# A change to a kernel

A Trainium2 kernel in raw Bass. Each change is traced through the code before it is run; then its result is given, and at the end why.

## The inputs

From the reference program:

~~~python
kernel_name = 'mk_audio_tower_d2_tok_audfeat1024_r4_413e8f'
~~~

The reference program's inputs, by name, type and shape:

~~~text
x: float32 [8, 128, 256]
L0_tok_W: float32 [256, 128]
L0_tok_b: float32 [256]
L0_attn_Wq: float32 [256, 256]
L0_attn_Wk: float32 [256, 256]
L0_attn_Wv: float32 [256, 256]
L0_attn_Wo: float32 [256, 256]
L0_attn_bo: float32 [256]
L0_ffn_gate_w: float32 [8, 256]
L0_ffn_gate_b: float32 [8]
L0_ffn_w1: float32 [8, 256, 1024]
L0_ffn_b1: float32 [8, 1024]
L0_ffn_w2: float32 [8, 1024, 256]
L0_ffn_b2: float32 [8, 256]
L1_attn_ln_gamma: float32 [256]
L1_attn_ln_beta: float32 [256]
L1_attn_Wq: float32 [256, 256]
L1_attn_bq: float32 [256]
L1_attn_Wk: float32 [256, 256]
L1_attn_bk: float32 [256]
L1_attn_Wv: float32 [256, 256]
L1_attn_bv: float32 [256]
L1_attn_Wo: float32 [256, 256]
L1_attn_bo: float32 [256]
L1_attn_mu: float32 [1, 1, 1, 1]
L1_ffn_weight: float32 [256, 256]
L1_ffn_bias: float32 [256]
~~~

## The kernel

This version passes the check below. Parts that the changes do not touch are left out, as marked.

~~~python
from contextlib import ExitStack
import concourse.bass as bass
from concourse import mybir
F32 = mybir.dt.float32
BF16 = mybir.dt.bfloat16
I32 = mybir.dt.int32
U32 = mybir.dt.uint32
U8 = mybir.dt.uint8
ALU = mybir.AluOpType
ACT = mybir.ActivationFunctionType
AX = mybir.AxisListType.X
P = 128
B, C_IN, T = 8, 128, 256
D, HEADS = 256, 16
DH = D // HEADS
QT = T // P
TILES = B * QT
TOKENS = TILES * P
DC = D // P
EXPERTS, HID = 8, 1024
HC = HID // P
TOPK = 2
PAIRS = HEADS // 2
MOE_TILES = (TOKENS * TOPK + EXPERTS * (P - 1)) // P
SLOTS = MOE_TILES * P
LN_EPS = 1e-5
# ... lines 27 to 37 left out
ROWS = SLOTS6 * DH
SHIFT_ROW = ROWS
Q_SLOTS = ((0, 1, 2), (3, 4), (5,))
K_SLOTS = ((0, 3, 5), (1, 4), (2,))
HALVES = HEADS // 2
def wait(eng, sem, count):
    if not (isinstance(count, int) and count <= 0):
        eng.wait_ge(sem, count)
def stages(batch, first, last):
    return not isinstance(batch, int) or first <= batch <= last
# ... lines 48 to 52 left out
def one(index):
    return bass.ds(index, 1)
def tower_kernel(nc, a, out):
    with ExitStack() as ctx:
# ... lines 57 to 67 left out
        w1T = sb("w1T", [P, 4, DC, D], F32)
# ... lines 69 to 72 left out
        bv1 = sb("bv1", [P, D], F32)
        bo1 = sb("bo1", [P, D], F32)
        ffn_b = sb("ffn_b", [P, D], F32)
        cols = sb("cols", [P, 4, DC], F32)
        neg_mu = sb("neg_mu", [P, 1], F32)
        ones_row = sb("ones_row", [1, P], F32)
        onesb = sb("onesb", [P, P], BF16)
        before = sb("before", [P, P], BF16)
# ... lines 81 to 86 left out
        gates = sb("gates", [P, TILES, TOPK], F32)
        pos = sb("pos", [P, TOPK, TILES], I32)
        ypos = sb("ypos", [P, TOPK, QT], I32)
# ... lines 90 to 140 left out
        wraw = carve([9, DC, D], F32, 4)
# ... lines 142 to 155 left out
        qkp = [carve([3, DC, T], BF16, 2) for _ in range(2)]
        qkr = [carve([DC, T], F32, 4) for _ in range(2)]
        stackq = carve([2, HEADS, T], BF16, 2)
        stackk = carve([2, HEADS, T], BF16, 2)
        vaug = carve([2, QT, HEADS, 32], F32, 4)
# ... lines 161 to 163 left out
        mT = carve([T], BF16, 2)
# ... lines 165 to 177 left out
        first = carve([2, PAIRS, 2, 512], F32, 4)
        second = carve([4, 2, 512], F32, 4)
        stackq1 = carve([2, HEADS, T], BF16, 2)
        stackk1 = carve([2, HEADS, T], BF16, 2)
        n_y = w0T[:, 0:TOPK]
# ... lines 183 to 186 left out
        n_xT = carve([DC, T], F32, 4)
        n_qkp = [carve([3, DC, T], BF16, 2) for _ in range(2)]
        n_qkr = [carve([DC, T], F32, 4) for _ in range(2)]
        n_vaug = carve([2, QT, HEADS, 32], F32, 4)
# ... lines 191 to 193 left out
        n_oT = carve([DC, T], F32, 4)
        n_gate = carve([QT, TOPK], F32, 4)
# ... lines 196 to 200 left out
        amax = carve([2, QT], F32, 4)
# ... lines 202 to 217 left out
        psum = ctx.enter_context(nc.psum_tensor("psum", [P, 8, 512], F32))
# ... lines 219 to 221 left out
        misc = [psum[:, 6, :], psum[:, 7, :]]
        turned = psum[:, 4:6, :]
        xg = nc.dram_tensor("xg", (EXPERTS * CAP, D), F32, kind="Internal").ap()
        yg = nc.dram_tensor("yg", (SLOTS, D), F32, kind="Internal").ap()
# ... lines 226 to 243 left out
        y_in = [sem(f"y_in{u}") for u in range(2)]
        S = {n: sem(n) for n in names}
        x_in = [sem(f"x_in{u}") for u in range(2)]
        LAST = B - 1
        def upto(eng, name, b, each=1):
            wait(eng, S[name], each * ((min(b, LAST) if isinstance(b, int) else b) + 1))
        def parity_count(k, u, d):
            return k + (u + d) // 2 + 1
# ... lines 252 to 256 left out
        def settled(eng):
            eng.sem_inc(S["settle"], 1)
        def batches(eng, iteration):
            for b in range(-2, 2):
                iteration(b, b % 2, b // 2)
            with eng.Fori(0, (B - 4) // 2) as it:
                for u in range(2):
                    iteration(it * 2 + (2 + u), u, it + 1)
            for b in range(B - 2, B + 2):
                iteration(b, b % 2, b // 2)
# ... lines 267 to 270 left out
        def load_tile(sp, i):
            r = sp.value_load(tile_row[0:1, i:i + 1], min_val=0, max_val=EXPERTS * CAP - P)
            sp.dma_start(xt_in[:, i % 2], xg[bass.ds(r, P), :]).then_inc(x_ld[i % 2], 16)
        def zero_tails(eng, experts):
            eng.wait_ge(S["set_done"], 1)
            eng.wait_ge(S["p_step"], 1)
            for e in experts:
# ... lines 278 to 284 stand in the diff
            @block.sync
            def _(sp):
                def load_x(b, u, k):
                    wait(sp, S["scans_done"], 2 * (b - 1))
                    sp.dma_start(xin[:, u, :], a["x"][one(b), :, :].rearrange("o c t -> c (o t)")).then_inc(x_in[u], 16)
                def spread_row(dst, name, landed):
                    sp.dma_start(dst[:], row(a[name]).to_broadcast(list(dst.shape))).then_inc(landed, 16)
                load_x(0, 0, 0)
# ... lines 293 to 298 stand in the diff
                    sp.dma_start(wraw[:, 4 + i], a[name].rearrange("(j p) i -> p j i", p=P)).then_inc(S["w_in"], 16)
                sp.dma_start(graw[0:EXPERTS, :], a["L0_ffn_gate_w"]).then_inc(S["w_in"], 16)
# ... lines 301 to 306 stand in the diff
                            sp.dma_start(cols[:, i, :], a[name].rearrange("(j p) -> p j", p=P)).then_inc(S["w_in"], 16)
                            continue
                        for j in range(DC):
                            sp.dma_start(cols[:, i, j:j + 1], a[name][j * P:(j + 1) * P].rearrange("(h d o) -> d h o", h=HALVES, o=1)
                                         ).then_inc(S["w_in"], 16)
# ... lines 312 to 316 left out
                def spread(b, u, part, which, done, landed):
                    sp.wait_ge(done, b + 1)
                    if part == 0 and which == 0:
                        settled(sp)
                        wait(sp, S["st_mm"], PAIRS * (b - 1))
                    stack = (stackq, stackk)[which]
                    for slot in (Q_SLOTS, K_SLOTS)[which][part]:
                        sp.dma_start(stack[DH * slot:DH * (slot + 1), u].rearrange("d h t -> d (h t)"),
                                     qkp[which][:, part].rearrange("p j t -> p (j t)")).then_inc(landed, 16)
# ... lines 326 to 342 stand in the diff
                        load_w2(5)
                    if isinstance(b, int) and b == 1:
                        sp.wait_ge(S["wT_mm"], WT_STEPS)
# ... lines 346 to 351 stand in the diff
                zero_tails(sp, range(0, EXPERTS, 2))
                sp.wait_ge(S["p_step"], TILE_E_STEP)
# ... lines 354 to 360 left out
            def _(pool):
# ... lines 362 to 380 left out
                pool.affine_select(out=identb[:], in_=identb[:], compare_op=ALU.not_equal, fill=1.0, base=0,
                                   pattern=[[-1, P]], channel_multiplier=1).then_inc(S["consts"], 1)
                pool.affine_select(out=causal[:], in_=causal[:], compare_op=ALU.is_ge, fill=NEG, base=0,
                                   pattern=[[-1, P]], channel_multiplier=1).then_inc(S["consts"], 1)
                pool.memset(zeros[:], 0.0).then_inc(S["set_done"], 1)
                pool.dma_start(gate_b[:], row(a["L0_ffn_gate_b"]).to_broadcast([P, EXPERTS])).then_inc(scat[0], 16)
                pool.dma_start(neg_mu[:], a["L1_attn_mu"].rearrange("a b c d -> (a b) (c d)").to_broadcast([P, 1])
                               ).then_inc(scat[1], 16)
                def norm_scale(b, n, got, s_eps, s_rstd):
                    pool.wait_ge(got, QT * (b + 1))
                    settled(pool)
                    pool.tensor_scalar(veps[:, n, :], mv[:, n, :, 1], LN_EPS, None, ALU.add).then_inc(s_eps, 1)
                    pool.wait_ge(s_eps, b + 1)
                    pool.tensor_tensor(rstd[:, n, :], veps[:, n, :], half_exp[:], ALU.pow).then_inc(s_rstd, 1)
                def iteration(b, u, k):
# ... lines 396 to 406 left out
                    if stages(b - 2, 0, LAST):
                        pool.wait_ge(S["xslot_done"], b)
                        settled(pool)
                        for c in range(TOPK):
                            for q in range(QT):
                                pool.indirect_dma_start(
                                    out=xg, out_offset=bass.IndirectOffsetOnAxis(ap=xslot[:, c, q:q + 1], axis=0),
                                    in_=x2h[:, u, q, :], in_offset=None).then_inc(scat[u], 16)
                batches(pool, iteration)
                for u in range(2):
                    pool.wait_ge(scat[u], 16 + 16 * TOPK * QT * B // 2)
                pool.dma_start(w2s[:, EXPERTS - 1], a["L0_ffn_w2"][EXPERTS - 1].rearrange("(c p) n -> p c n", p=P)
# ... lines 419 to 426 stand in the diff
                    if n % 4 < 2:
                        src = src.rearrange("p k (h d) -> p k d h", h=HALVES)
                        w = w.rearrange("p k (d h) -> p k d h", h=HALVES)
                    act.wait_ge(S["wT_mm"], n + 2)
                    act.activation(w, src, ACT.Copy, scale=DH ** -0.5 if n % 4 == 0 else 1.0).then_inc(S["wT_done"], 1)
# ... lines 432 to 442 left out
                act.activation(tok_wT[:], misc[0][:, 0:D], ACT.Copy, scale=0.5).then_inc(S["wT_done"], 1)
                for n in range(4):
                    weight_copy(n)
# ... lines 446 to 451 stand in the diff
                        wait(act, S["v_mm"], b + 1)
                        act.copy(xT.rearrange("p c t -> p (c t)"), misc[1]).then_inc(S["xT_done"], 1)
                    if stages(b - 2, 0, LAST):
                        act.wait_ge(S["xt2_mm"], b - 1)
                        act.copy(x2T.rearrange("p c t -> p (c t)"), misc[0]).then_inc(S["xt2_done"], 1)
# ... lines 457 to 492 left out
                batches(act, iteration)
                zero_tails(act, range(1, EXPERTS, 2))
            @block.vector
# ... lines 496 to 502 stand in the diff
                                      ALU.subtract).then_inc(rest, 1)
                def split_last(b, which, second, last):
                    dve.wait_ge(second, b + 1)
                    dve.tensor_tensor(qkp[which][:, 2], qkr[which], qkp[which][:, 1], ALU.subtract).then_inc(last, 1)
                def statistics(b, n, s_stat, s_mv):
                    settled(dve)
                    for q in range(QT):
                        dve.bn_stats(bst[:, n, q, :], h[:, one(b * QT + q), :].rearrange("p o d -> p (o d)")).then_inc(s_stat, 1)
                    dve.wait_ge(s_stat, QT * (b + 1))
                    settled(dve)
                    for q in range(QT):
                        dve.bn_aggr(mv[:, n, q, :], bst[:, n, q, :]).then_inc(s_mv, 1)
# ... lines 515 to 525 left out
                def gate_logits(g):
# ... lines 527 to 531 left out
                    ins = dve.tensor_tensor(g_l[:], misc[1][:, 0:QT * EXPERTS].rearrange("p (q e) -> p q e", q=QT),
# ... lines 533 to 536 left out
                def choose_experts(g):
# ... lines 538 to 543 left out
                    for q in range(QT):
                        ins = dve.max(top[:, q, :], g_p[:, q, :])
                    link(g, ins)
                    settled(dve)
                    for q in range(QT):
                        ins = dve.max_index(topi[:, q, :], top[:, q, :], g_p[:, q, :])
# ... lines 550 to 556 left out
                def rank_tokens(g, u, before_it):
# ... lines 558 to 562 left out
                    for c in range(TOPK):
                        link(g, dve.tensor_tensor(sel[:, c], hot2[:, c], rk[:], ALU.mult))
                    link(g, dve.tensor_reduce(rk2[:], sel[:], AX, ALU.add))
                    dve.tensor_copy(rank[:, :, bass.ds(g * QT, QT)], rk2[:])
                    dve.wait_ge(scat[1 - u], before_it)
                    dve.scalar_tensor_tensor(out=xslot[:], in0=topf[:], scalar=float(CAP), in1=rk2[:], op0=ALU.mult,
# ... lines 569 to 577 stand in the diff
                            dve.wait_ge(S["sn_mm"], PAIRS * b + p + 1)
                            dve.tensor_reduce(mx[:, 2 * p:2 * p + 2, :],
                                              area3[p % 3][:, :, 0:3 * P].rearrange("p i (n k) -> p i n k", k=P),
                                              AX, ALU.max).then_inc(S["mx_done"], 1)
                        dve.wait_ge(S["mx_done"], PAIRS * (b + 1))
# ... lines 583 to 680 left out
            def _(pe):
# ... lines 682 to 709 left out
                def project_rows(bank, w, done):
                    for j in range(DC):
                        for c in range(DC):
                            mm = pe.matmul(bank[:, j * T:(j + 1) * T], w0T[:, w, c, j * P:(j + 1) * P], xT[:, c, :],
                                           start=(c == 0), stop=(c == DC - 1))
                    mm.then_inc(done, 1)
                def project_tokens(bank, x, w, done):
                    for q in range(QT):
                        for c in range(DC):
                            mm = pe.matmul(bank[:, q * D:(q + 1) * D], x[:, c, q * P:(q + 1) * P], w(c),
                                           start=(c == 0), stop=(c == DC - 1))
                    mm.then_inc(done, 1)
# ... lines 722 to 756 left out
                def weigh_values(b, u, g):
                    pe.wait_ge(S["exp_done"], PAIRS * b + 2 * g + 2)
                    if g == 0:
                        upto(pe, "v_done", b + 1)
                        wait(pe, S["on_done"], QT * b)
                    if g == 2:
                        wait(pe, S["oT_done"], b)
                    for kt in range(QT):
                        for i in range(4):
                            pr = probs[:, 2 * g + i // 2, i % 2]
                            dst = pv_out[32 * i:32 * i + 32, g]
                            mm = pe.matmul(dst if kt == 0 else dst[:, P:T], vaug[:, u, kt, head_of(4 * g + i), :],
                                           pr[:, 0:T] if kt == 0 else pr[:, T:T + P], start=(kt == 0), stop=(kt == 1))
                    mm.then_inc(S["pv_mm"], 1)
                def iteration(b, u, k):
# ... lines 772 to 777 left out
                    if stages(b + 1, 0, LAST):
                        pe.wait_ge(S["xh_done"], QT * (b + 2))
                        wait(pe, S["h1_done"], b - 1)
                        turn(misc[1], lambda q, c: xh[:, q, c * P:(c + 1) * P], S["xT_mm"])
# ... lines 782 to 788 stand in the diff
                        pe.wait_ge(S["xn_done"], QT * (b - 1))
                        wait(pe, S["xslot_done"], b - 1)
                        upto(pe, "h0_done", b + 1)
                        turn(misc[0], lambda q, c: x2h[:, u, q, c * P:(c + 1) * P], S["xt2_mm"])
# ... lines 793 to 879 left out
        with nc.Block() as block:
            @block.sync
            def _(sp):
                def iteration(i, u):
                    if i == 2:
                        sp.dma_start(w8, a["L1_ffn_weight"].rearrange("(j p) i -> p j i", p=P)).then_inc(S["w8_in"], 16)
                    v = 1 - u
                    if has(i + 3) and i + 3 >= 1:
                        wait(sp, S["tx_mm"], i + 2)
                        load_tile(sp, i + 3)
                        wait(sp, S["l1_hi"], i + 4 - W1_BUFS)
                        load_w1(sp, i + 3)
                    if has(i):
                        sp.wait_ge(S["y_ev"], i + 1)
                        sp.dma_start(yg[i * P:(i + 1) * P, :], yt[:, u]).then_inc(y_st[u], 16)
# ... lines 895 to 897 left out
            HALF = HC // 2
            @block.scalar
            def _(act):
                def iteration(i, u):
                    v = 1 - u
                    if has(i + 1):
# ... lines 904 to 906 left out
                        for c in range(HALF):
                            ins = act.activation(hidT[:, v, c, :], psum[:, 2 * v, c * P:(c + 1) * P], ACT.Relu,
                                                 bias=b1c[:, v, c:c + 1])
# ... lines 910 to 919 left out
            def _(dve):
# ... lines 921 to 950 left out
                def iteration(i, u):
                    v = 1 - u
                    if has(i + 1):
# ... lines 954 to 959 left out
                        for c in range(HALF, HC):
                            ins = dve.tensor_scalar(hidT[:, v, c, :], psum[:, 2 * v + 1, (c - HALF) * P:(c - HALF + 1) * P],
# ... lines 962 to 977 left out
            def _(pe):
# ... lines 979 to 991 left out
                def iteration(i, u):
# ... lines 993 to 1000 left out
                    if has(i):
# ... lines 1002 to 1024 left out
                        for c in range(HC):
                            mm = pe.matmul(psum[:, 4 + u, 0:D], hidT[:, u, c, :],
# ... lines 1027 to 1041 stand in the diff
                def spread(b, u, part, which, done, landed):
                    sp.wait_ge(done, b + 1)
                    if part == 0 and which == 0:
                        settled(sp)
                        wait(sp, S["s2_mm"], PAIRS * (b - 1))
                    stack = (stackq1, stackk1)[which]
                    for slot in (Q_SLOTS, K_SLOTS)[which][part]:
                        sp.dma_start(stack[DH * slot:DH * (slot + 1), u].rearrange("d h t -> d (h t)"),
                                     n_qkp[which][:, part].rearrange("p j t -> p (j t)")).then_inc(landed, 16)
                def iteration(b, u, k):
                    if stages(b + 1, 0, LAST):
                        spread(b + 1, 1 - u, 0, 0, S["n_qh"], S["n_stkq"])
                        spread(b + 1, 1 - u, 0, 1, S["n_kh"], S["n_stkk"])
                        spread(b + 1, 1 - u, 1, 0, S["n_qm"], S["n_stkq"])
# ... lines 1056 to 1062 stand in the diff
                    pool.wait_ge(got, QT * (b + 1))
                    settled(pool)
                    scale, shift = (1.0 + LN1_EPS, LN_EPS * LN1_EPS) if n == 0 else (1.0, LN_EPS)
# ... lines 1066 to 1097 stand in the diff
                def function(out, in_, f):
                    if f == ACT.Exp:
                        return act.activation(out, in_, ACT.Exp)
                    return act.activation(out, in_, ACT.Sigmoid, bias=neg_mu[:])
                def iteration(b, u, k):
                    v = 1 - u
                    def pass1(p):
                        if stages(b, 0, LAST):
                            act.wait_ge(S["s1_mm"], PAIRS * b + p + 1)
                            function(first[:, u, p], area[p % 2], FIRST[u]).then_inc(S["f1_done"], 1)
                    def high(which, got, landed, done):
                        act.wait_ge(got, b + 2)
                        wait(act, landed, 16 * SLOTS6 * (b + 1))
                        for j in range(DC):
                            ins = act.activation(n_qkp[which][:, 0, j], misc[which][:, j * T:(j + 1) * T], ACT.Identity,
                                                 bias=cols[:, 2 + which, j:j + 1])
                        ins.then_inc(done, 1)
# ... lines 1115 to 1146 stand in the diff
                    pass1(7)
                    if stages(b, 0, LAST):
                        for p in range(PAIRS):
# ... lines 1150 to 1160 stand in the diff
                        dve.bn_stats(n_bst[:, n, q, :], h[:, one(b * QT + q), :].rearrange("p o d -> p (o d)")).then_inc(s_stat, 1)
                    dve.wait_ge(s_stat, QT * (b + 1))
                    settled(dve)
                    for q in range(QT):
                        dve.bn_aggr(n_mom[:, n, q, :], n_bst[:, n, q, :]).then_inc(s_mv, 1)
                def split_rest(b, which, got, rest):
                    dve.wait_ge(got, b + 1)
                    for j in range(DC):
                        ins = dve.scalar_tensor_tensor(out=n_qkr[which][:, j], in0=misc[which][:, j * T:(j + 1) * T],
                                                       scalar=cols[:, 2 + which, j:j + 1], in1=n_qkp[which][:, 0, j],
                                                       op0=ALU.add, op1=ALU.subtract)
                    ins.then_inc(rest, 1)
                def split_last(b, which, second_part, last):
                    dve.wait_ge(second_part, b + 1)
                    dve.tensor_tensor(n_qkp[which][:, 2], n_qkr[which], n_qkp[which][:, 1], ALU.subtract).then_inc(last, 1)
# ... lines 1176 to 1188 stand in the diff
                        o1 = turned.rearrange("p q (h c) -> p q h c", c=32)
                        for q in range(QT):
                            dve.reciprocal(n_rr[:, q, :], o1[:, q, :, DH]).then_inc(S["n_rr"], 1)
                        for q in range(QT):
                            dve.wait_ge(S["n_rr"], QT * (b - 1) + q + 1)
                            wait(dve, S["n_ot2"], b - 1)
                            dve.tensor_tensor(n_onat[:, q].rearrange("p (j h d) -> p h j d", j=DC, d=DH),
                                              o1[:, q, :, 0:DH].rearrange("p (h j) d -> p h j d", j=DC),
                                              n_rr[:, q, :].rearrange("p (h j o) -> p h j o", j=DC, o=1).to_broadcast([P, HALVES, DC, DH]),
                                              ALU.mult).then_inc(S["n_on"], 1)
                    if stages(b + 1, 0, LAST):
                        wait(dve, S["n_qm"], b + 1)
# ... lines 1201 to 1241 stand in the diff
                        for q in range(QT):
                            dve.tensor_scalar(x3[:, one((b - 1) * QT + q), :], h[:, one((b - 1) * QT + q), :],
                                              n_mom[:, 1, q, 0:1], n_rs[:, 1, q:q + 1], ALU.subtract,
                                              ALU.mult).then_inc(S["x3_done"], 1)
                        dve.wait_ge(S["x3_done"], QT * b)
                        wait(dve, S["am_done"], 2 * (b - 1))
                        settled(dve)
                        dve.tensor_reduce(amax[:, 0], x3[:, bass.ds((b - 1) * QT, QT), :], AX, ALU.max,
# ... lines 1250 to 1256 stand in the diff
                def turn(bank, src, done):
                    for c in range(DC):
                        for q in range(QT):
                            mm = pe.transpose(bank[:, c * T + q * P:c * T + (q + 1) * P], src(q, c), ident[:])
                    mm.then_inc(done, 1)
                def project_rows(bank, w, done):
                    for j in range(DC):
                        for c in range(DC):
# ... lines 1265 to 1276 stand in the diff
                        for kt in range(QT):
                            mm = pe.matmul(area[p % 2][:, i, kt * T:(kt + 1) * T],
# ... lines 1279 to 1281 left out
                def weigh_values(b, u, g):
                    products_made(pe, b, 2 * g)
                    products_made(pe, b, 2 * g + 1)
                    if g == 0:
                        pe.wait_ge(S["n_v_done"], b + 1)
                        wait(pe, S["n_on"], QT * b)
                    for kt in range(QT):
                        for i in range(4):
                            mm = pe.matmul(pv_out[32 * i:32 * i + 32, g], n_vaug[:, u, kt, head_of(4 * g + i), :],
                                           first[:, u, 2 * g + i // 2, i % 2, kt * T:(kt + 1) * T],
                                           start=(kt == 0), stop=(kt == QT - 1))
                    mm.then_inc(S["n_pv"], 1)
                def iteration(b, u, k):
                    v = 1 - u
                    def pass1(p):
                        if stages(b, 0, LAST):
                            if p == 0:
                                pe.wait_ge(S["n_stkq"], 16 * SLOTS6 * (b + 1))
                                pe.wait_ge(S["n_stkk"], 16 * SLOTS6 * (b + 1))
                            if p < 2:
                                wait(pe, S["f2_done"], PAIRS * b - 1 + p)
# ... lines 1303 to 1346 stand in the diff
                                pe.wait_ge(S["f1_done"], PAIRS * b + 7 + p)
# ... lines 1348 to 1356 stand in the diff
                for b in range(B):
                    sp.wait_ge(S["f_out"], b + 1)
# ... lines 1359 to 1362 left out
            def _(act):
# ... lines 1364 to 1369 left out
                def rounded(b):
# ... lines 1371 to 1373 left out
                    act.activation(f_o[:, b % 2].rearrange("p q d -> p (q d)"), psum[:, 4 + b % 2, :], ACT.Copy,
                                   scale=scale_o).then_inc(S["f_o"], 1)
# ... lines 1376 to 1481 left out
~~~

## The check

Each version is built for the chip and then run in the instruction-level simulator with its race detector on. The run must end, and the outputs must be finite and agree with the reference within bounds. A version can fail by a data race, a semaphore race, a deadlock, NaN or inf, wrong values, a read of memory that it has not written, or a refusal by the build. The simulator fills memory that was never written with NaN and refuses most reads of bytes that still belong to an earlier tile.

## Change 1, to the kernel above

~~~diff
--- before.py
+++ after.py
@@ -278,7 +278,7 @@
                 n = eng.value_load(cnt[0:1, e:e + 1], min_val=0, max_val=TOKENS)
                 eng.dma_start(xg[bass.ds(n + e * CAP, P), :], zeros[:]).then_inc(S["zfill"], 16)
         TILE_E_STEP = 14
-        LATE_LOADS = 16 * 16
+        LATE_LOADS = 17 * 16
         WT_STEPS = 10
         PLAN_STEPS = 19
         with nc.Block() as block:
@@ -293,6 +293,8 @@
                 sp.dma_start(wraw[:, 8, :, 0:C_IN],
                              a["L0_tok_W"].rearrange("(j p) i -> p j i", p=P)).then_inc(S["w_tok"], 16)
                 spread_row(tok_b, "L0_tok_b", S["w_tok"])
+                for i, name in enumerate(["L0_attn_Wq", "L0_attn_Wk", "L0_attn_Wv", "L0_attn_Wo"]):
+                    sp.dma_start(wraw[:, i], a[name].rearrange("(j p) i -> p j i", p=P)).then_inc(S["w_heads"], 16)
                 load_x(1, 1, 0)
                 spread_row(bo0, "L0_attn_bo", S["w_in"])
                 for i, name in enumerate(["L1_attn_Wq", "L1_attn_Wk", "L1_attn_Wv", "L1_attn_Wo"]):
@@ -301,6 +303,9 @@
                 sp.dma_start(b1raw[0:EXPERTS, :], a["L0_ffn_b1"]).then_inc(S["w_in"], 16)
                 for dst, name in ((bv1, "L1_attn_bv"), (bo1, "L1_attn_bo"), (ffn_b, "L1_ffn_bias")):
                     spread_row(dst, name, S["w_in"])
+                sp.wait_ge(S["consts"], 15)
+                sp.dma_start(stackk[SHIFT_ROW:SHIFT_ROW + 1].rearrange("o u h t -> o (u h t)").rearrange("o (a b) -> o a b", b=P),
+                             onesb[0:2 * HEADS * QT, :]).then_inc(S["w_in"], 16)
                 with nc.allow_non_contiguous_dma(reason="256 scalars each, one per partition"):
                     for i, name in enumerate(["L1_attn_ln_gamma", "L1_attn_ln_beta", "L1_attn_bq", "L1_attn_bk"]):
                         if i < 2:
@@ -326,17 +331,6 @@
                 def iteration(b, u, k):
                     if stages(b + 2, 2, LAST):
                         load_x(b + 2, u, k + 1)
-                    if stages(b, 0, LAST):
-                        sp.wait_ge(S["mT_done"], b + 1)
-                        sp.dma_start(stackq[SHIFT_ROW:SHIFT_ROW + 1, u], mT[0:HEADS, :]).then_inc(S["mrow"], 16)
-                    if stages(b + 1, 0, LAST):
-                        v = 1 - u
-                        spread(b + 1, v, 0, 0, S["qh_done"], S["stk_q"])
-                        spread(b + 1, v, 0, 1, S["kh_done"], S["stk_k"])
-                        spread(b + 1, v, 1, 0, S["qm_done"], S["stk_q"])
-                        spread(b + 1, v, 1, 1, S["km_done"], S["stk_k"])
-                        spread(b + 1, v, 2, 0, S["ql_done"], S["stk_q"])
-                        spread(b + 1, v, 2, 1, S["kl_done"], S["stk_k"])
                     if isinstance(b, int) and b == 0:
                         load_w2(0)
                         load_w2(4)
@@ -346,6 +340,21 @@
                         for e in range(1, 4):
                             load_w2(e)
                         load_b2()
+                    if stages(b, 0, LAST):
+                        sp.wait_ge(S["mT_done"], b + 1)
+                        sp.dma_start(stackq[SHIFT_ROW:SHIFT_ROW + 1, u], mT[0:HEADS, :]).then_inc(S["mrow"], 16)
+                    if stages(b + 1, 0, LAST):
+                        v = 1 - u
+                        both = not isinstance(b, int) or b >= 0
+                        spread(b + 1, v, 0, 0, S["qh_done"], S["stk_q"])
+                        if both:
+                            spread(b + 1, v, 0, 1, S["kh_done"], S["stk_k"])
+                        spread(b + 1, v, 1, 0, S["qm_done"], S["stk_q"])
+                        if both:
+                            spread(b + 1, v, 1, 1, S["km_done"], S["stk_k"])
+                        spread(b + 1, v, 2, 0, S["ql_done"], S["stk_q"])
+                        if both:
+                            spread(b + 1, v, 2, 1, S["kl_done"], S["stk_k"])
                 batches(sp, iteration)
                 sp.wait_ge(S["xT_mm"], B)
                 load_w2(6)
@@ -419,8 +428,6 @@
                                ).then_inc(S["w_late"], 16)
             @block.scalar
             def _(act):
-                for i, name in enumerate(["L0_attn_Wq", "L0_attn_Wk", "L0_attn_Wv", "L0_attn_Wo"]):
-                    act.dma_start(wraw[:, i], a[name].rearrange("(j p) i -> p j i", p=P)).then_inc(S["w_heads"], 16)
                 def weight_copy(n):
                     src = psum[:, n % 4, :].rearrange("p (k o) -> p k o", o=P)
                     w = (w0T, w1T)[n // 4][:, n % 4].rearrange("p c (j o) -> p (c j) o", o=P)
@@ -446,6 +453,11 @@
                 def iteration(b, u, k):
                     v = 1 - u
                     if isinstance(b, int) and b == 0:
+                        for part, done in enumerate((S["kh_done"], S["km_done"], S["kl_done"])):
+                            act.wait_ge(done, 1)
+                            for slot in K_SLOTS[part]:
+                                act.dma_start(stackk[DH * slot:DH * (slot + 1), 0].rearrange("d h t -> d (h t)"),
+                                              qkp[1][:, part].rearrange("p j t -> p (j t)")).then_inc(S["stk_k"], 16)
                         late_copies()
                     if stages(b + 1, 0, LAST):
                         act.wait_ge(S["xT_mm"], b + 2)
@@ -496,7 +508,8 @@
             def _(dve):
                 dve.memset(decay, 1.0 - ALPHA).then_inc(S["ones_done"], 1)
                 dve.memset(xslot[:], 0).then_inc(S["xslot_done"], 1)
-                dve.wait_ge(S["ones_done"], 1)
+                dve.memset(vaug[:, :, :, :, DH:32], 1.0).then_inc(S["ones_done"], 1)
+                dve.wait_ge(S["ones_done"], 2)
                 def split_rest(b, which, first, rest):
                     dve.wait_ge(first, b + 1)
                     dve.tensor_tensor(qkr[which], misc[which].rearrange("p (c t) -> p c t", c=DC), qkp[which][:, 0],
@@ -569,9 +582,6 @@
                                              op1=ALU.add).then_inc(S["xslot_done"], 1)
                     assert step[0] == GATE_STEPS, step[0]
                 def iteration(b, u, k):
-                    if isinstance(b, int) and b == 0:
-                        dve.memset(vaug[:, :, :, :, DH:32], 1.0).then_inc(S["ones_done"], 1)
-                        dve.memset(stackk[SHIFT_ROW:SHIFT_ROW + 1], 1.0).then_inc(S["ones_done"], 1)
                     if stages(b, 0, LAST):
                         wait(dve, S["mneg_done"], 2 * b)
                         for p in range(PAIRS):
@@ -782,7 +792,7 @@
                     if isinstance(b, int) and b == 0:
                         pe.wait_ge(S["wT_done"], WT_STEPS + 3)
                         pe.wait_ge(S["consts"], 15)
-                        pe.wait_ge(S["ones_done"], 3)
+                        pe.wait_ge(S["ones_done"], 2)
                     if stages(b, 0, LAST):
                         scores_for_max(b, u)
                     if stages(b - 2, 0, LAST):
@@ -1027,15 +1037,13 @@
                                            w2s[:, one(e), c, :].rearrange("p o n -> p (o n)"), start=(c == 0), stop=(c == HC - 1))
                         mm.then_inc(S["l2_mm"], 1)
                 moe_tiles(iteration)
-        POOL_PAIRS = (2, 5)
+        def all_batches(iteration):
+            for b in range(-2, B + 2):
+                iteration(b, b % 2, b // 2)
         def products_made(eng, b, p):
             if p < 0:
                 b, p = b - 1, p + PAIRS
-            if p in POOL_PAIRS:
-                wait(eng, S["prodP"], len(POOL_PAIRS) * b + POOL_PAIRS.index(p) + 1)
-            else:
-                mine = [x for x in range(PAIRS) if x not in POOL_PAIRS]
-                wait(eng, S["prodD"], len(mine) * b + mine.index(p) + 1)
+            wait(eng, S["prodD"], PAIRS * b + p + 1)
         with nc.Block() as block:
             @block.sync
             def _(sp):
@@ -1056,7 +1064,7 @@
                         spread(b + 1, 1 - u, 1, 1, S["n_km"], S["n_stkk"])
                         spread(b + 1, 1 - u, 2, 0, S["n_ql"], S["n_stkq"])
                         spread(b + 1, 1 - u, 2, 1, S["n_kl"], S["n_stkk"])
-                batches(sp, iteration)
+                all_batches(iteration)
             @block.gpsimd
             def _(pool):
                 def norm_scale(b, n, got, s_eps, s_rstd):
@@ -1066,32 +1074,29 @@
                     pool.tensor_scalar(n_veps[:, n, :], n_mom[:, n, :, 1], scale, shift, ALU.mult, ALU.add).then_inc(s_eps, 1)
                     pool.wait_ge(s_eps, b + 1)
                     pool.tensor_tensor(n_rs[:, n, :], n_veps[:, n, :], half_exp[:], ALU.pow).then_inc(s_rstd, 1)
-                def multiply(b, u, p):
-                    pool.wait_ge(S["f2_done"], PAIRS * b + p + 1)
-                    pool.tensor_tensor(first[:, u, p], first[:, u, p], second[:, p % 4], ALU.mult).then_inc(S["prodP"], 1)
+                def gather(b, u):
+                    pool.wait_ge(S["ypos_done"], 2 * (b + 1))
+                    wait(pool, S["comb_done"], 4 * b)
+                    settled(pool)
+                    for c in range(TOPK):
+                        for q in range(QT):
+                            pool.indirect_dma_start(
+                                out=n_y[:, c, q, :], out_offset=None, in_=yg,
+                                in_offset=bass.IndirectOffsetOnAxis(ap=ypos[:, c, q:q + 1], axis=0)).then_inc(y_in[u], 16)
                 def iteration(b, u, k):
-                    if stages(b + 2, 0, LAST):
-                        pool.wait_ge(S["ypos_done"], 2 * (b + 3))
-                        wait(pool, S["comb_done"], 4 * (b + 2))
-                        settled(pool)
-                        for c in range(TOPK):
-                            for q in range(QT):
-                                pool.indirect_dma_start(
-                                    out=n_y[:, c, q, :], out_offset=None, in_=yg,
-                                    in_offset=bass.IndirectOffsetOnAxis(ap=ypos[:, c, q:q + 1], axis=0)).then_inc(y_in[u], 16)
                     if stages(b - 1, 0, LAST):
                         pool.wait_ge(S["n_xh"], QT * b)
                         v = h[:, bass.ds((b - 1) * QT, QT), :]
                         pool.tensor_tensor(v, v, bo1[:].rearrange("p (o d) -> p o d", o=1).to_broadcast([P, QT, D]),
                                            ALU.add).then_inc(S["n_hbo"], 1)
+                    if stages(b + 3, 1, LAST):
+                        gather(b + 3, 1 - u)
                     if stages(b + 2, 0, LAST):
                         norm_scale(b + 2, 0, S["n_mv"], S["n_eps"], S["n_rstd"])
                     if stages(b - 1, 0, LAST):
                         norm_scale(b - 1, 1, S["m_mv"], S["m_eps"], S["m_rstd"])
-                    if stages(b, 0, LAST):
-                        for p in POOL_PAIRS:
-                            multiply(b, u, p)
-                batches(pool, iteration)
+                gather(0, 0)
+                all_batches(iteration)
             @block.scalar
             def _(act):
                 FIRST = (ACT.Exp, ACT.Sigmoid)
@@ -1115,32 +1120,34 @@
                     def second_part(which, got, done):
                         act.wait_ge(got, b + 2)
                         act.copy(n_qkp[which][:, 1], n_qkr[which]).then_inc(done, 1)
+                    def turned_x(c):
+                        if stages(b + 1, 0, LAST):
+                            act.wait_ge(S["n_xT_mm"], b + 2)
+                            wait(act, S["n_v_mm"], b + 1)
+                            act.activation(n_xT[:, c], misc[1][:, c * T:(c + 1) * T], ACT.Identity,
+                                           scale=cols[:, 0, c:c + 1], bias=cols[:, 1, c:c + 1]).then_inc(S["n_xT_done"], 1)
+                    turned_x(0)
                     pass1(0)
+                    turned_x(1)
                     pass1(1)
-                    pass1(2)
                     if stages(b - 1, 0, LAST):
                         act.wait_ge(S["n_pv"], 4 * b)
                         wait(act, S["n_ot1"], b - 1)
                         act.copy(n_oa, pv_out).then_inc(S["n_oa"], 1)
-                    if stages(b + 1, 0, LAST):
-                        act.wait_ge(S["n_xT_mm"], b + 2)
-                        wait(act, S["n_v_mm"], b + 1)
-                        for c in range(DC):
-                            ins = act.activation(n_xT[:, c], misc[1][:, c * T:(c + 1) * T], ACT.Identity,
-                                                 scale=cols[:, 0, c:c + 1], bias=cols[:, 1, c:c + 1])
-                        ins.then_inc(S["n_xT_done"], 1)
+                    pass1(2)
                     pass1(3)
                     if stages(b + 1, 0, LAST):
                         high(0, S["n_q_mm"], S["n_stkq"], S["n_qh"])
                     pass1(4)
                     if stages(b + 1, 0, LAST):
                         high(1, S["n_k_mm"], S["n_stkk"], S["n_kh"])
-                        second_part(0, S["n_qr"], S["n_qm"])
-                    pass1(5)
                     if stages(b - 1, 0, LAST):
                         act.wait_ge(S["n_ot2"], b)
                         wait(act, S["n_wo"], b - 1)
                         act.copy(n_oT.rearrange("p c t -> p (c t)"), misc[0]).then_inc(S["n_oT"], 1)
+                    if stages(b + 1, 0, LAST):
+                        second_part(0, S["n_qr"], S["n_qm"])
+                    pass1(5)
                     if stages(b + 1, 0, LAST):
                         second_part(1, S["n_kr"], S["n_km"])
                     pass1(6)
@@ -1150,11 +1157,9 @@
                             act.wait_ge(S["s2_mm"], PAIRS * b + p + 1)
                             products_made(act, b, p - 4)
                             function(second[:, p % 4], area[p % 2], FIRST[v]).then_inc(S["f2_done"], 1)
-                batches(act, iteration)
+                all_batches(iteration)
             @block.vector
             def _(dve):
-                dve.memset(n_vaug[:, :, :, :, DH:32], 1.0).then_inc(S["set_done"], 1)
-                dve.memset(amax[:, 1], 0.0).then_inc(S["set_done"], 1)
                 def statistics(b, n, s_stat, s_mv):
                     settled(dve)
                     for q in range(QT):
@@ -1176,13 +1181,24 @@
                 def multiply(b, u, p):
                     dve.wait_ge(S["f2_done"], PAIRS * b + p + 1)
                     dve.tensor_tensor(first[:, u, p], first[:, u, p], second[:, p % 4], ALU.mult).then_inc(S["prodD"], 1)
+                def places(b):
+                    dve.tensor_copy(ypos[:], pos[:, :, bass.ds(b * QT, QT)]).then_inc(S["ypos_done"], 1)
+                    dve.tensor_copy(n_gate, gates[:, bass.ds(b * QT, QT), :]).then_inc(S["ypos_done"], 1)
                 def iteration(b, u, k):
                     v = 1 - u
                     if stages(b + 2, 0, LAST):
-                        wait(dve, y_in[v], 64 * (parity_count(k, u, 1)))
-                        dve.tensor_copy(ypos[:], pos[:, :, bass.ds((b + 2) * QT, QT)]).then_inc(S["ypos_done"], 1)
-                        wait(dve, S["comb_done"], 4 * (b + 2))
-                        dve.tensor_copy(n_gate, gates[:, bass.ds((b + 2) * QT, QT), :]).then_inc(S["ypos_done"], 1)
+                        dve.wait_ge(y_in[u], 64 * (parity_count(k, u, 2)))
+                        dve.wait_ge(S["ypos_done"], 2 * (b + 3))
+                        for c in range(TOPK):
+                            for q in range(QT):
+                                hv = h[:, one((b + 2) * QT + q), :].rearrange("p o d -> p (o d)")
+                                if c == 1:
+                                    dve.wait_ge(S["comb_done"], 4 * (b + 2) + q + 1)
+                                dve.scalar_tensor_tensor(out=hv, in0=n_y[:, c, q, :], scalar=n_gate[:, q, c:c + 1], in1=hv,
+                                                         op0=ALU.mult, op1=ALU.add).then_inc(S["comb_done"], 1)
+                        dve.wait_ge(S["comb_done"], 4 * (b + 3))
+                    if stages(b + 3, 1, LAST):
+                        places(b + 3)
                     if stages(b - 1, 0, LAST):
                         dve.wait_ge(S["n_ot1"], b)
                         wait(dve, S["n_on"], QT * (b - 1))
@@ -1201,41 +1217,34 @@
                         split_rest(b + 1, 0, S["n_qh"], S["n_qr"])
                         split_rest(b + 1, 1, S["n_kh"], S["n_kr"])
                     if stages(b + 2, 0, LAST):
-                        dve.wait_ge(y_in[u], 64 * (parity_count(k, u, 2)))
-                        dve.wait_ge(S["ypos_done"], 2 * (b + 3))
-                        for c in range(TOPK):
-                            for q in range(QT):
-                                hv = h[:, one((b + 2) * QT + q), :].rearrange("p o d -> p (o d)")
-                                if c == 1:
-                                    dve.wait_ge(S["comb_done"], 4 * (b + 2) + q + 1)
-                                dve.scalar_tensor_tensor(out=hv, in0=n_y[:, c, q, :], scalar=n_gate[:, q, c:c + 1], in1=hv,
-                                                         op0=ALU.mult, op1=ALU.add).then_inc(S["comb_done"], 1)
-                        dve.wait_ge(S["comb_done"], 4 * (b + 3))
                         wait(dve, S["n_xh"], QT * (b + 2))
                         statistics(b + 2, 0, S["n_stat"], S["n_mv"])
                     if stages(b + 1, 0, LAST):
                         split_last(b + 1, 0, S["n_qm"], S["n_ql"])
-                        dve.wait_ge(S["n_v_mm"], b + 2)
-                        dve.tensor_tensor(n_vaug[:, v, :, :, 0:DH], misc[1].rearrange("p (q h d) -> p q h d", q=QT, h=HEADS),
-                                          bv1[:].rearrange("p (o h d) -> p o h d", o=1, h=HEADS).to_broadcast([P, QT, HEADS, DH]),
-                                          ALU.add).then_inc(S["n_v_done"], 1)
-                        split_last(b + 1, 1, S["n_km"], S["n_kl"])
                     if stages(b - 1, 0, LAST):
                         dve.wait_ge(S["n_wo"], b)
                         dve.wait_ge(S["n_hbo"], b)
                         hv = h[:, bass.ds((b - 1) * QT, QT), :]
                         dve.tensor_tensor(hv, misc[0].rearrange("p (q d) -> p q d", q=QT), hv, ALU.add).then_inc(S["n_h3"], 1)
-                        dve.wait_ge(S["n_h3"], b)
-                        wait(dve, S["x3_done"], QT * (b - 1))
-                        statistics(b - 1, 1, S["m_stat"], S["m_mv"])
                     if stages(b + 2, 0, LAST):
                         wait(dve, S["n_xT_mm"], b + 2)
                         dve.wait_ge(S["n_rstd"], b + 3)
                         for q in range(QT):
                             dve.tensor_scalar(n_xh[:, q:q + 1, :], h[:, one((b + 2) * QT + q), :], n_mom[:, 0, q, 0:1],
                                               n_rs[:, 0, q:q + 1], ALU.subtract, ALU.mult).then_inc(S["n_xh"], 1)
+                    if stages(b + 1, 0, LAST):
+                        split_last(b + 1, 1, S["n_km"], S["n_kl"])
+                    if stages(b - 1, 0, LAST):
+                        dve.wait_ge(S["n_h3"], b)
+                        wait(dve, S["x3_done"], QT * (b - 1))
+                        statistics(b - 1, 1, S["m_stat"], S["m_mv"])
+                    if stages(b + 1, 0, LAST):
+                        dve.wait_ge(S["n_v_mm"], b + 2)
+                        dve.tensor_tensor(n_vaug[:, v, :, :, 0:DH], misc[1].rearrange("p (q h d) -> p q h d", q=QT, h=HEADS),
+                                          bv1[:].rearrange("p (o h d) -> p o h d", o=1, h=HEADS).to_broadcast([P, QT, HEADS, DH]),
+                                          ALU.add).then_inc(S["n_v_done"], 1)
                     for p in range(PAIRS):
-                        if p not in POOL_PAIRS and stages(b, 0, LAST):
+                        if stages(b, 0, LAST):
                             multiply(b, u, p)
                     if stages(b - 1, 0, LAST):
                         dve.wait_ge(S["m_rstd"], b)
@@ -1250,7 +1259,10 @@
                                           apply_absolute_value=True).then_inc(S["am_done"], 1)
                         dve.wait_ge(S["am_done"], 2 * b - 1)
                         dve.tensor_tensor(amax[:, 1], amax[:, 1], amax[:, 0], ALU.max).then_inc(S["am_done"], 1)
-                batches(dve, iteration)
+                places(0)
+                dve.memset(n_vaug[:, :, :, :, DH:32], 1.0).then_inc(S["set_done"], 1)
+                dve.memset(amax[:, 1], 0.0).then_inc(S["set_done"], 1)
+                all_batches(iteration)
             @block.tensor
             def _(pe):
                 pe.wait_ge(S["set_done"], 3)
@@ -1265,12 +1277,11 @@
                             mm = pe.matmul(bank[:, j * T:(j + 1) * T], w1T[:, w, c, j * P:(j + 1) * P], n_xT[:, c, :],
                                            start=(c == 0), stop=(c == DC - 1))
                     mm.then_inc(done, 1)
-                def project_tokens(bank, x, w, done):
-                    for q in range(QT):
-                        for c in range(DC):
-                            mm = pe.matmul(bank[:, q * D:(q + 1) * D], x[:, c, q * P:(q + 1) * P], w1T[:, w, c, :],
-                                           start=(c == 0), stop=(c == DC - 1))
-                    mm.then_inc(done, 1)
+                def project_token_tile(bank, x, w, q):
+                    for c in range(DC):
+                        mm = pe.matmul(bank[:, q * D:(q + 1) * D], x[:, c, q * P:(q + 1) * P], w1T[:, w, c, :],
+                                       start=(c == 0), stop=(c == DC - 1))
+                    return mm
                 def scores(b, u, p, done):
                     for i in range(2):
                         hd = 2 * p + i
@@ -1303,44 +1314,47 @@
                             else:
                                 pe.wait_ge(S["f1_done"], PAIRS * b + p - 1)
                             scores(b, u, p, S["s1_mm"])
-                    pass1(0)
-                    pass1(1)
-                    if stages(b - 1, 0, LAST):
-                        weigh_values(b - 1, v, 2)
-                    pass1(2)
-                    if stages(b - 1, 0, LAST):
-                        weigh_values(b - 1, v, 3)
                     if stages(b + 1, 0, LAST):
                         pe.wait_ge(S["n_xh"], QT * (b + 2))
                         wait(pe, S["n_v_done"], b + 1)
                         turn(misc[1], lambda q, c: n_xh[:, q, c * P:(c + 1) * P], S["n_xT_mm"])
+                    pass1(0)
+                    if stages(b - 1, 0, LAST):
+                        weigh_values(b - 1, v, 2)
+                    pass1(1)
+                    pass1(2)
+                    if stages(b - 1, 0, LAST):
+                        weigh_values(b - 1, v, 3)
                     pass1(3)
+                    if stages(b + 1, 0, LAST):
+                        pe.wait_ge(S["n_xT_done"], DC * (b + 2))
+                        wait(pe, S["n_h3"], b - 1)
+                        project_rows(misc[0], 0, S["n_q_mm"])
                     if stages(b - 1, 0, LAST):
                         pe.wait_ge(S["n_oa"], b)
                         for q in range(QT):
                             for g in range(4):
                                 mm = pe.transpose(turned[:, q, g * P:(g + 1) * P], n_oa[:, g, q * P:(q + 1) * P], ident[:])
                         mm.then_inc(S["n_ot1"], 1)
-                    if stages(b + 1, 0, LAST):
-                        pe.wait_ge(S["n_xT_done"], b + 2)
-                        wait(pe, S["n_h3"], b - 1)
-                        project_rows(misc[0], 0, S["n_q_mm"])
                     pass1(4)
                     if stages(b + 1, 0, LAST):
                         project_rows(misc[1], 1, S["n_k_mm"])
-                    pass1(5)
                     if stages(b - 1, 0, LAST):
                         pe.wait_ge(S["n_on"], QT * b)
                         upto(pe, "n_qr", b + 1)
                         turn(misc[0], lambda q, c: n_onat[:, q, c * P:(c + 1) * P], S["n_ot2"])
+                    pass1(5)
+                    if stages(b - 1, 0, LAST):
+                        pe.wait_ge(S["n_oT"], b)
+                        project_token_tile(misc[0], n_oT, 3, 0)
                     pass1(6)
+                    if stages(b - 1, 0, LAST):
+                        project_token_tile(misc[0], n_oT, 3, 1).then_inc(S["n_wo"], 1)
+                    pass1(7)
                     if stages(b + 1, 0, LAST):
                         pe.wait_ge(S["n_kr"], b + 2)
-                        project_tokens(misc[1], n_xT, 2, S["n_v_mm"])
-                    pass1(7)
-                    if stages(b - 1, 0, LAST):
-                        pe.wait_ge(S["n_oT"], b)
-                        project_tokens(misc[0], n_oT, 3, S["n_wo"])
+                        project_token_tile(misc[1], n_xT, 2, 0)
+                        project_token_tile(misc[1], n_xT, 2, 1).then_inc(S["n_v_mm"], 1)
                     if stages(b, 0, LAST):
                         for p in range(PAIRS):
                             if p < 2:
@@ -1348,9 +1362,10 @@
                             else:
                                 pe.wait_ge(S["f2_done"], PAIRS * b + p - 1)
                             scores(b, u, p, S["s2_mm"])
-                            if p in (5, 7):
-                                weigh_values(b, u, (p - 5) // 2)
-                batches(pe, iteration)
+                            if p == 6:
+                                weigh_values(b, u, 0)
+                        weigh_values(b, u, 1)
+                all_batches(iteration)
         with nc.Block() as block:
             @block.sync
             def _(sp):
~~~

### Trace

1. Hunks in order.
- `LATE_LOADS` goes from 16*16 to 17*16.
- The four `w_heads` loads move from the ACT queue to the SP queue.
- SP gains `sp.wait_ge(S["consts"], 15)` and a DMA from `onesb` into `stackk[SHIFT_ROW]`, on `w_in`.
- SP's `load_w2` calls now come before the `mT_done` row and the spreads; batch 0's K spreads leave SP.
- ACT at b == 0 issues batch 0's K spreads on `stk_k`.
- DVE sets the ones columns of `vaug` in its preamble; the `stackk` memset goes; `ones_done` waits become 2.
- In the L1 block `POOL_PAIRS` and `prodP` go, all products are on DVE (`prodD`), and loops are unrolled by `all_batches`.
- Gather and `ypos` run a batch ahead (`places`, `gather`, `y_in`, `comb_done`).
- ACT, DVE and PE orders change; `n_xT_done` counts per chunk; `project_token_tile` splits a bank (`misc`).

2. Is 17 the `w_in` count? Loads: bo0 1, L1 weights 4, graw 1, b1raw 1, spread rows 3, gamma and beta 2, bq and bk 2·DC = 4. That is 16; the shift row makes 17. It closes.

3. Is the shift row DMA well formed? The destination holds 2·16·256 = 8192 bf16 elements, viewed as [1,64,128]. The source `onesb[0:2*HEADS*QT, :]` is 64 × 128 = 8192, also BF16, so HWDGE casts nothing. `mT[0:HEADS, :]` to a one-partition row is the same form. The source is guarded by `consts` 15, the count PE also uses. SP's first x load, the token weights and the `w_heads` loads are issued before that wait. Whether any of the 15 increments needs a later SP load lies in omitted lines; the printed ones are on Pool behind no printed wait.

4. Who orders that row before PE's first scores? PE at b == 0 waits `wT_done` `WT_STEPS + 3`, which ACT reaches through late copies, each behind `wT_mm`. The late transposes need `wraw[:, 4 + i]`, loaded on `w_in`, for which LATE_LOADS is the total. The wait using LATE_LOADS is omitted, but its value now includes the row. `ones_done` retains two increments, decay and `vaug`, and PE asks for 2.

5. Can ACT's K spread for batch 0 hang or race? ACT waits `kh_done`, `km_done`, `kl_done` ≥ 1, all batch 0 work of iteration −1. Six slots (3+2+1) give 96 on `stk_k`, the same total. Could SP's batch 1 increments fill that count early? SP needs `kh_done` 2. The L0 producer is omitted; the L1 counterpart, `high`, waits `landed` for the previous batch before overwriting `n_qkp`. The K spreads ahead of the late copies wait only for iteration −1 work, so no printed cycle forms through them.

6. Do the earlier `load_w2` calls hit live bytes? Experts 1 to 3 keep the explicit `sp.wait_ge(S["wT_mm"], WT_STEPS)`. Experts 0, 4, 5 formerly came after `mT_done` 1 and now do not. Their addresses are omitted, so an overlap is possible but not shown. Likewise `vaug` is set earlier; its other columns are already written for batch 0 before iteration 0, which makes overlap with the late part of `wraw` unlikely.

7. L1 gather counts. `places(0)` brings `ypos_done` to 2; `gather(0, 0)` waits 2 and adds 4·16 = 64 to `y_in[0]`. DVE b=−2: u=0, k=−1, `parity_count(k,u,2)` = −1+1+1 = 1, wait 64; `ypos_done` ≥ 2; `comb_done` reaches 4. `places(1)` then overwrites `ypos` and `n_gate`: the gather has landed and the combine is awaited. Pool b=−2 `gather(1, 1)` waits `ypos_done` 4 and `comb_done` 4, and signals `y_in[1]`. DVE b=−1: −1+1+1 = 1, matching. Middle b=2: batch 4, u=0, k=1 gives 3, the third even batch. Last: Pool b=4 gathers batch 7, DVE b=5 consumes it with 2+1+1 = 4. All close.

8. Does Pool's order deadlock with DVE? Pool adds `bo1` first (`n_xh` QT·b is old), then gathers on `places(b + 3)`, which DVE issues right after its combine, then `norm_scale(b + 2)`. DVE's `n_hbo` wait for h3 therefore needs only Pool's first item. `n_rstd` needs `n_mv`, raised before that wait on DVE. No cycle.

9. Middle trip, PE against ACT.
- PE turns x(b+1), issues s1(0), weighs g=2, s1(1), s1(2) after f1(0), weighs g=3, and s1(3) after f1(1).
- ACT does `turned_x(0)`, f1(0), `turned_x(1)`, f1(1), then `n_oa` on `n_pv` 4b, which g=3 has already raised.
- PE waits `n_xT_done` DC·(b+2), both chunks.
- s1(4) needs f1(2), behind only `n_oa`.
- PE projects K, and ACT's `high(1)` takes it. The turn into `misc[0]` needs `n_on` (DVE after `n_ot1`) and `n_qr` (DVE after `n_qh`).
- ACT copies `n_oT` before f1(5); PE tile 0 waits that. s1(6) needs f1(4), s1(7) needs f1(5). All closes.

10. DVE in that trip: combine, `n_on`, split rests, statistics, `split_last` Q (`n_qm`, after `n_oT`), h3 on `n_wo`, x̂, `split_last` K (`n_km`, after f1(5)), `n_v_mm` after s1(7), then products. None of these depends on a pass 2 result. The writing of `n_xh` waits `n_xT_mm` b+2, raised by this trip's first PE turn.

11. Do the split token tiles disturb accumulation or collide? Tile 0 finishes both its matmuls before s1(6), which uses `area`. Tile 1's `start` clears bits over bank and quadrants but not data, as the Trainium skill's PSUM page states. Tile 0 is complete, so nothing is lost. DVE reads only after `n_wo`; ACT has left the bank by `n_oT`. The V tiles wait `n_kr`, and the next turn waits `n_v_done`.

12. Products: the count is 8b+p+1 for every p. ACT's `second` reuse at p=7 needs product 3; PE's s2(7) needs f2(5), which needs product 1. g=0 after p=6 needs products 0 and 1; g=1 needs 2 and 3. For p<4 the helper maps to b−1, p+4. `weigh_values` g=0 waits `n_on` QT·b, so the turned banks are free. `prodP` has no remaining waiter.

13. Boundaries: at b=8 PE runs only b−1 items; `upto` clamps `n_qr` to 8. `wait` skips integers ≤ 0. `set_done` still reaches 3, one from Pool and two from DVE.

14. Weighing: no certain fault follows. The riskiest access is PE's first read of the DMA-written `stackk` shift row, closed by `LATE_LOADS = 17 * 16` through the late weights. The omitted addresses of step 6 remain the doubt. The forecast is a pass.

Verdict before the run: it passes the check (chance of passing: 75 in 100).

### Result

The version passed the check. It also gave the right result on a Trainium2 chip.

## Why change 1 passed

A near version failed with a semaphore race:

~~~text
SemaphoreRace: Pool (I-377) increments semaphore 118:ones_done from 2 to 3 and is not ordered after DVE (I-1076)'s wait for it >= 2, which can be met by DVE (I-1072) (incremented it to 1), DVE (I-1074) (incremented it to 2) and also by DVE (I-1072) (incremented it to 1) and this update: on hardware the wait may pass after either.
~~~

From that version to this one:

~~~diff
--- before.py
+++ after.py
@@ -279,5 +279,5 @@
                 eng.dma_start(xg[bass.ds(n + e * CAP, P), :], zeros[:]).then_inc(S["zfill"], 16)
         TILE_E_STEP = 14
-        LATE_LOADS = 16 * 16
+        LATE_LOADS = 17 * 16
         WT_STEPS = 10
         PLAN_STEPS = 19
@@ -304,4 +304,7 @@
                 for dst, name in ((bv1, "L1_attn_bv"), (bo1, "L1_attn_bo"), (ffn_b, "L1_ffn_bias")):
                     spread_row(dst, name, S["w_in"])
+                sp.wait_ge(S["consts"], 15)
+                sp.dma_start(stackk[SHIFT_ROW:SHIFT_ROW + 1].rearrange("o u h t -> o (u h t)").rearrange("o (a b) -> o a b", b=P),
+                             onesb[0:2 * HEADS * QT, :]).then_inc(S["w_in"], 16)
                 with nc.allow_non_contiguous_dma(reason="256 scalars each, one per partition"):
                     for i, name in enumerate(["L1_attn_ln_gamma", "L1_attn_ln_beta", "L1_attn_bq", "L1_attn_bk"]):
@@ -393,7 +396,4 @@
                 pool.dma_start(neg_mu[:], a["L1_attn_mu"].rearrange("a b c d -> (a b) (c d)").to_broadcast([P, 1])
                                ).then_inc(scat[1], 16)
-                pool.wait_ge(S["consts"], 15)
-                pool.wait_ge(S["set_done"], 1)
-                pool.memset(stackk[SHIFT_ROW:SHIFT_ROW + 1], 1.0).then_inc(S["ones_done"], 1)
                 def norm_scale(b, n, got, s_eps, s_rstd):
                     pool.wait_ge(got, QT * (b + 1))
@@ -793,5 +793,5 @@
                         pe.wait_ge(S["wT_done"], WT_STEPS + 3)
                         pe.wait_ge(S["consts"], 15)
-                        pe.wait_ge(S["ones_done"], 3)
+                        pe.wait_ge(S["ones_done"], 2)
                     if stages(b, 0, LAST):
                         scores_for_max(b, u)
~~~

The easiest place to break was the new `dve.wait_ge(S["ones_done"], 2)`. In the printed code both counts come from DVE itself, the `decay` and `vaug` memsets, so no other increment can meet the wait in place of one of them.

The near version filled the shift row by a Pool memset raising the same `ones_done`, gated on `consts` and `set_done`, neither shown to order it after DVE's wait or after the two increments which that wait counted. The message names the pair: DVE (I-1076) waiting for 2 could be met by I-1072 and I-1074, or by I-1072 and Pool (I-377). The deciding rule is this: an increment that a `>=` wait did not count, and that can meet the wait in place of one that it counted, must be ordered after the wait or after the increments that the wait counted.

Here the Pool memset is gone, and the row comes by an SP DMA from `onesb` counted on `w_in`. PE's `ones_done` count falls from 3 to 2, and `LATE_LOADS` rises to 17 × 16 = 272 because the printed `w_in` loads are 1 + 4 + 2 + 3 + 2 + 4 = 16, plus the row. In the kernel before the change all three increments were DVE's, the third issued after its wait for 1. Whether the near version's wait would pass early on a chip was not run.

The trace in hindsight. The forecast was right. Step 4 decided it: it found `ones_done` left with "two increments, decay and `vaug`", and tied the DMA-written row to `LATE_LOADS`. It tested PE's wait for 2 only; DVE's own wait for 2, where the near version raced, was listed in step 1 but never examined. One sentence of step 10 is false as written: it ends its list with the products and then says "None of these depends on a pass 2 result", but `multiply` waits `f2_done`; the claim holds only for the items before the products. Step 9's "has already raised" is too strong: ACT can reach its `n_pv` wait before PE's g=3, which comes only after s1(2), but g=3 does not need `n_oa`, so no cycle follows. Recounted, 16 loads plus one, 8192 elements, six slots giving 96, and the parity counts 1, 1, 3 and 4 stand. Step 4's order rests on the left-out wait that uses `LATE_LOADS`, step 3's on left-out `consts` increments; step 6's `vaug` remark was a guess. The pass settles, for the simulator, the doubt over experts 0, 4 and 5; the chip run adds only that its result was right.

To carry over. When a one-time fill moves to another engine, list every engine that increments its semaphore and check each wait with a lower count, not only the final reader's. When the fill becomes a DMA on a shared load counter, recount that total.
